# A change to a kernel

A Trainium2 kernel in raw Bass. Each change is traced through the code before it is run; then its result is given, and at the end why.

## The inputs

From the reference program:

~~~python
kernel_name = 'mk_macaron_d1_jaxref_r8_c5fa5e'
_drawn_inputs = setup_inputs
def setup_inputs(seed: int=0):
    np.random.seed(seed)
    _w = jnp.asarray
    def _L0_attn_setup():
        import jax, jax.numpy as jnp
        import numpy as np
        import math
        T = 0.28
        EPS = 1e-06
        D_MODEL = 128
        N_HEADS = 16
        D_K = D_MODEL // N_HEADS
        def compute_radius(t, epsilon):
            raw = math.sqrt(4.0 * t * math.log(1.0 / epsilon))
            return max(int(math.ceil(raw * 2.0)), 1)
        RADIUS = compute_radius(T, EPS)
        WIN = RADIUS + 1
        key = jax.random.key(seed)
        ks = jax.random.split(key, 5)
        B, S = (2, 512)
        x = jax.random.normal(ks[0], (B, S, D_MODEL), dtype=jnp.float32)
        scale = 1.0 / math.sqrt(D_MODEL)
        Wq = jax.random.normal(ks[1], (D_MODEL, D_MODEL), dtype=jnp.float32) * scale
        Wk = jax.random.normal(ks[2], (D_MODEL, D_MODEL), dtype=jnp.float32) * scale
        Wv = jax.random.normal(ks[3], (D_MODEL, D_MODEL), dtype=jnp.float32) * scale
        Wo = jax.random.normal(ks[4], (D_MODEL, D_MODEL), dtype=jnp.float32) * scale
        return {'x': x, 'Wq': Wq, 'Wk': Wk, 'Wv': Wv, 'Wo': Wo}
    _L0_attn_in = _L0_attn_setup()
    def _L0_ffn_setup():
        import jax, jax.numpy as jnp
        import numpy as np
        D = 128
        H = 512
        E = 8
        K = 2
        B, S = (4, 256)
        key = jax.random.key(seed)
        ks = jax.random.split(key, 8)
        def lin(k, fan_in, shape):
            bound = 1.0 / np.sqrt(fan_in)
            return jax.random.uniform(k, shape, jnp.float32, -bound, bound)
        return {'x': jax.random.normal(ks[0], (B, S, D), jnp.float32), 'Wg': lin(ks[1], D, (D, E)), 'bg': lin(ks[2], D, (E,)), 'W1': lin(ks[3], D, (E, D, H)), 'b1': lin(ks[4], D, (E, H)), 'W2': lin(ks[5], H, (E, H, D)), 'b2': lin(ks[6], H, (E, D))}
    _L0_ffn_in = _L0_ffn_setup()
    _d = {'L0_attn_x': _L0_attn_in['x'], 'L0_attn_Wq': _L0_attn_in['Wq'], 'L0_attn_Wk': _L0_attn_in['Wk'], 'L0_attn_Wv': _L0_attn_in['Wv'], 'L0_attn_Wo': _L0_attn_in['Wo'], 'L0_ffn_Wg': _L0_ffn_in['Wg'], 'L0_ffn_bg': _L0_ffn_in['bg'], 'L0_ffn_W1': _L0_ffn_in['W1'], 'L0_ffn_b1': _L0_ffn_in['b1'], 'L0_ffn_W2': _L0_ffn_in['W2'], 'L0_ffn_b2': _L0_ffn_in['b2']}
    _x0 = _d['L0_attn_x']
    _d['L0_attn_x'] = jax.random.normal(jax.random.fold_in(jax.random.key(seed), 1), (32, 256, 128), dtype=_x0.dtype)
    del _x0
    return _d
def setup_inputs(seed=0):
    import zlib
    import numpy as np
    out = dict(_drawn_inputs(seed))
    spreads = {}
    factors = {'L0_ffn_bg': 4.247, 'L0_ffn_b1': 8.0, 'L0_ffn_b2': 6.171}
    for name, (base, spread) in spreads.items():
        noise = np.random.default_rng([zlib.crc32(name.encode()), seed]).standard_normal(out[name].shape)
        drawn = base * np.exp(spread * noise) if base else spread * noise
        out[name] = jnp.asarray(drawn.astype(out[name].dtype))
    for name, factor in factors.items():
        out[name] = (out[name] * factor).astype(out[name].dtype)
    return out
~~~

## The kernel

This version passes the check below. Parts that the changes do not touch are left out, as marked.

~~~python
from contextlib import ExitStack
import concourse.bass as bass
from concourse import mybir
F32 = mybir.dt.float32
F16 = mybir.dt.float16
BF16 = mybir.dt.bfloat16
I32 = mybir.dt.int32
U32 = mybir.dt.uint32
ALU = mybir.AluOpType
ACT = mybir.ActivationFunctionType
X = mybir.AxisListType.X
P = 128
D = 128
E = 8
H = 512
HC = H // P
# ... lines 17 to 24 left out
J = 16
C = 4
JC = J // C
CH = 8
JH = J // CH
# ... lines 30 to 36 stand in the diff
PARTS = ((0, 1), (2, 3))
# ... lines 38 to 74 stand in the diff
    for stream in streams.values():
        for _ in stream:
            pass
class Steps:
    def __init__(self, eng, sem):
        self.eng, self.sem, self.n = eng, sem, 0
    def did(self, ins):
        ins.then_inc(self.sem, 1)
        self.n += 1
# ... lines 84 to 86 left out
class Tile:
    def __init__(self, f, p, at, first_of_part, first_in_map, n_tiles):
        self.p, self.at = p, at
# ... lines 90 to 96 stand in the diff
    G = N // (P * J)
    NP = len(PARTS)
    GROUP = P * J
    TILES = G * J
    HT = [(2 * GROUP * len(gs) - E) // SLOT_TILE + E for gs in PARTS]
    FIRST = [sum(HT[:p]) for p in range(NP)]
    IN_MAP = [sum(-(-n // LOADS) * LOADS for n in HT[:p]) for p in range(NP)]
    MAP = IN_MAP[-1] + -(-HT[-1] // LOADS) * LOADS
    NT = sum(HT)
    HT_MAX = max(HT)
    REGION = [GROUP * len(gs) + TAIL for gs in PARTS]
    SLOTS = [E * n + SPARE * SLOT_TILE for n in REGION]
    PART_OF = [p for p, gs in enumerate(PARTS) for g in gs]
# ... lines 110 to 118 stand in the diff
            return ctx.enter_context(nc.sbuf_tensor(name, shape, dt))
        def sem(name):
            return ctx.enter_context(nc.semaphore(name))
        def sems(name, n):
            return [sem(f"{name}{i}") for i in range(n)]
# ... lines 124 to 141 left out
        slots_all = sb("slots_all", [P, TILES * 2], U32)
        stats = sb("stats", [P, J // 2, 6], F32)
        rstd = sb("rstd", [P, 2, J], F32)
        var_eps = sb("var_eps", [P, 2, J], F32)
        std = sb("std", [P, 2, J], F32)
# ... lines 147 to 153 stand in the diff
        top = sb("top", [P, 2, J], F32)
        cand = sb("cand", [P, J * E], F32)
# ... lines 156 to 162 left out
        slot_base = sb("slot_base", [P, E], F32)
        slot_f = sb("slot_f", [P, J * 2], F32)
        y_in = sb("y_in", [P, J // 2, 2, D], F32)
# ... lines 166 to 173 left out
        y_sb = sb("y_sb", [P, 4, 2, D], F32)
        xsT = sb("xsT", [P, 4, 2, SLOT_TILE], F16)
        counts_i = sb("counts_i", [P, E], I32)
        n_tiles_i = sb("n_tiles_i", [P, E], I32)
        n_tiles = sb("n_tiles", [P, E], F32)
        earlier = sb("earlier", [P, (E + 1) * E], F32)
        plan_t = sb("plan_t", [P, (E + 1) * E], F32)
# ... lines 181 to 193 stand in the diff
        b2_again = score[:].rearrange("p j w h -> p (j w h)")[:, E * D:2 * E * D].bitcast(F16)[:, 0:E * D]
        b1_rows = score[:].rearrange("p j w h -> p (j w h)")[0:E * HC, 2 * E * D:2 * E * D + P]
        class PlanScratch:
            def __init__(self, p):
                e1, n, row = E + 1, HT[p], xn_flat[0:1, :]
                self.begun = row[:, 0:(e1 + 1) * n]
# ... lines 200 to 209 stand in the diff
        turn_bank = bank[4:6]
        logit_bank, rank_bank = bank[4], bank[5]
# ... lines 212 to 217 left out
        pool_step = sem("pool_step")
# ... lines 219 to 232 left out
        hi_ready = sem("hi_ready")
        hl_ready = sem("hl_ready")
# ... lines 235 to 244 stand in the diff
        keys_multiplied = sem("keys_multiplied")
        channels_added = sem("channels_added")
# ... lines 247 to 256 left out
        out_stored = sem("out_stored")
        xsT_loaded = sems("xsT_loaded", 4)
        h_done = sem("h_done")
        h_gelu = sem("h_gelu")
        h_hi = sem("h_hi")
# ... lines 262 to 273 stand in the diff
        def carry_waits(eng):
            eng.sem_inc(waits_carried)
        NORMS = [(1, 0)] + [step for g in range(G) for step in ([(1, g + 1)] if g + 1 < G else []) + [(0, g)]]
        ROUTES_BEFORE = list(range(G)) + [G + sum(kind == 0 for kind, _ in NORMS[:i]) for i in range(len(NORMS))]
# ... lines 278 to 288 left out
        def _(sp):
            sp.dma_start(x_sb[:, 0:J * D], x_v[0]).then_inc(x_loaded, DMA)
            for dst, src in ((wg_sb[:], Wg), (bg_bc[:], bg.rearrange("(o e) -> o e", o=1).to_broadcast([P, E])),
# ... lines 292 to 295 left out
                sp.dma_start(dst, src).then_inc(consts_loaded, DMA)
            for g in range(1, G):
                sp.wait_ge(x_loaded, g * DMA)
                sp.dma_start(x_sb[:, g * J * D:(g + 1) * J * D], x_v[g]).then_inc(x_loaded, DMA)
                if g == 1:
                    sp.dma_start(w_stage[:, 0:BLOCKS // 2].rearrange("p (e c) d -> p e (c d)", e=E),
# ... lines 302 to 315 stand in the diff
            def load_x(t):
# ... lines 317 to 363 stand in the diff
                               pattern=[[1, P]], channel_multiplier=-1).then_inc(pool_step, 1)
            pool.affine_select(out=window_mask[:].rearrange("p (j w) -> p j w", w=W),
                               in_=window_mask[:].rearrange("p (j w) -> p j w", w=W), compare_op=ALU.is_ge,
                               fill=LOW, base=-RADIUS, pattern=[[1, RADIUS], [1, W]],
                               channel_multiplier=0).then_inc(pool_step, 1)
            pool.affine_select(out=earlier[:].rearrange("o (e f) -> o e f", f=E),
                               in_=earlier[:].rearrange("o (e f) -> o e f", f=E), compare_op=ALU.is_gt,
                               fill=0.0, base=0, pattern=[[1, E + 1], [-1, E]],
                               channel_multiplier=0).then_inc(pool_step, 1)
            pool.iota(e_iota[:].rearrange("p (j e) -> p j e", e=E), [[0, J], [1, E]], base=0,
                      channel_multiplier=0, allow_small_or_imprecise_dtypes=True).then_inc(pool_step, 1)
            pool.iota(part_i[:], [[0, 1]], base=0, channel_multiplier=1).then_inc(pool_step, 1)
            for p in range(NP):
                pool.iota(region[:, p, :], [[REGION[p], E + 1]], base=0, channel_multiplier=0,
                          allow_small_or_imprecise_dtypes=True).then_inc(pool_step, 1)
            pool.iota(tile_no[:], [[1, HT_MAX]], base=0, channel_multiplier=0,
                      allow_small_or_imprecise_dtypes=True).then_inc(pool_step, 1)
            pool.memset(ones16[:], 1.0).then_inc(pool_step, 1)
            pool.memset(chosen[:], 0.0).then_inc(pool_step, 1)
            pool.memset(slot_base[:], 0.0).then_inc(pool_step, 1)
            pool.memset(xnT[:], 0.0).then_inc(pool_step, 1)
            pool.wait_ge(pool_step, POOL_STEPS)
# ... lines 386 to 425 stand in the diff
                    yield from scatter_rows(0, g)
# ... lines 427 to 437 stand in the diff
                act.wait_ge(var_ready, r + 1)
                act.activation(std[:, kind, :], var_eps[:, kind, :], ACT.Sqrt).then_inc(std_ready, 1)
                yield
# ... lines 441 to 447 stand in the diff
                        ins = act.activation(xn[:, j, :], xt_of[r][j], ACT.Identity,
                                             bias=shift[:, kind, j:j + 1], scale=rstd[:, kind, j:j + 1])
                    ins.then_inc(xn_ready, 1)
                    yield
            def copy_xnT(r):
                for c in range(C):
                    act.wait_ge(xn_turned, r * C + (c + 1))
# ... lines 455 to 466 stand in the diff
                act.activation(gate_exp[:], gate_exp[:], ACT.Exp).then_inc(gate_exped, 1)
                yield
            def copy_qkv(g):
                for k in range(KV):
# ... lines 471 to 474 left out
                    act.copy(qkv[:, k, lo:3 * D], turn_bank[k % 2][:, lo:3 * D]).then_inc(qkv_ready, 1)
                    if k % 2:
                        yield
            def exponentials(g, h):
                mine = score[:, h * J // 2:(h + 1) * J // 2]
                act.wait_ge(score_ready, g * 2 + (h + 1))
                act.activation(mine, mine, ACT.Exp, scale=SCORE_SCALE).then_inc(prob_ready, 1)
# ... lines 482 to 493 left out
            def round_weights(part):
                n = BLOCKS // 2
                act.wait_ge(w_loaded, 2 * DMA)
# ... lines 497 to 499 left out
            for g in range(G):
                for r in (norm_before_route(0, g), norm_before_attention(g), norm_before_route(1, g)):
                    xt_of[r] = [xt(g * J + j) for j in range(J)]
            def first_pass(g):
# ... lines 504 to 511 stand in the diff
                act.wait_ge(pool_step, POOL_STEPS)
                act.wait_ge(consts_loaded, N_CONSTS * DMA)
# ... lines 514 to 524 left out
                for kind, g in NORMS:
# ... lines 526 to 530 left out
                    else:
# ... lines 532 to 539 stand in the diff
                        act.wait_ge(plan_ready, t.n // NT * NP + t.p + 1)
                    if t.at % LOADS == 0:
                        of_these = experts_of(mybir.EngineType.Activation, t)
                    e = of_these[t.at % LOADS]
# ... lines 544 to 560 left out
        def _(pe):
            def norm(r, route_logits=False):
                for c in range(C):
                    pe.wait_ge(xn_ready, r * C + (c + 1))
                    if c >= 2:
                        pe.wait_ge(xnT_ready, r * C + (c - 1))
# ... lines 567 to 570 left out
                if route_logits:
                    pe.wait_ge(xnT_ready, (r + 1) * C)
# ... lines 573 to 587 left out
            def make_qkv(g):
                pe.wait_ge(xnT_ready, (norm_before_attention(g) + 1) * C)
# ... lines 590 to 666 left out
            def experts():
# ... lines 668 to 680 left out
                def down(t, e):
                    if t.n >= 1:
                        pe.wait_ge(y_ready, t.n)
                    for half in range(2):
                        mine = slice(half * P, (half + 1) * P)
                        for c in range(HC):
                            if half == 0 and c % 2 == 0:
                                pe.wait_ge(h_split, 2 * t.n + (c // 2 + 1))
                            at = (e * HC + (c + E * HC)) * (2 * D)
# ... lines 690 to 699 left out
                earlier_tile = None
                for t in ALL_TILES:
                    if t.begins_late:
                        yield from down(*earlier_tile)
                    if t.at == 0:
                        pe.wait_ge(plan_ready, t.n // NT * NP + t.p + 1)
# ... lines 706 to 711 left out
                    earlier_tile = (t, e)
# ... lines 713 to 715 left out
        def _(dve):
            st, at = Steps(dve, norm_step), Steps(dve, attend_step)
            def statistics(r, t0, kind):
                if r:
                    dve.wait_ge(norm_ready, r)
                carry_waits(dve)
# ... lines 722 to 728 left out
                dve.tensor_scalar(var_eps[:, kind, :], spread[:, :, 2], 1.0 / D, LN_EPS, ALU.mult, ALU.add).then_inc(var_ready, 1)
# ... lines 730 to 733 left out
                dve.scalar_tensor_tensor(out=shift[:, kind, :], in0=mean, scalar=-1.0,
                                         in1=rstd[:, kind, :], op0=ALU.mult, op1=ALU.mult).then_inc(norm_ready, 1)
                yield
            def per_e(ap):
# ... lines 738 to 748 stand in the diff
                base = region[:, p, 0:E] if g == PARTS[p][0] else slot_base[:]
                dve.wait_ge(logits_ready, q + 1)
                st.did(dve.tensor_tensor(per_e(logits[:]), per_e(logit_bank[:, 0:J * E]),
                                         bg_bc[:].rearrange("p (o e) -> p o e", o=1).to_broadcast([P, J, E]), ALU.add))
# ... lines 753 to 770 left out
                dve.tensor_tensor(per_e(chosen[:, 0:J * E]), onehot[:, :, 0, :], onehot[:, :, 1, :],
                                  ALU.add).then_inc(chosen_ready, 1)
                st.did(dve.tensor_tensor(gate_exp[:, :, 0:E], per_e(logits[:]), bc_e(top[:, 0, :]), ALU.subtract))
                st.settle()
                dve.tensor_tensor(gate_exp[:, :, E], top[:, 1, :], top[:, 0, :], ALU.subtract).then_inc(gate_diff, 1)
# ... lines 776 to 787 left out
                dve.tensor_copy(slots_all[:, g * (J * 2):(g + 1) * (J * 2)], slot_f[:]).then_inc(slots_ready, 1)
# ... lines 789 to 795 left out
                st.did(dve.tensor_scalar(mine2[:, :, 0], gate_inv[:], 0.5 / WS, None, ALU.mult))
                st.did(dve.scalar_tensor_tensor(out=mine2[:, :, 1], in0=gate_exp[:, :, E], scalar=0.5 / WS,
                                                in1=gate_inv[:], op0=ALU.mult, op1=ALU.mult))
# ... lines 799 to 805 stand in the diff
                            ins = dve.scalar_tensor_tensor(out=xt(g * J + j), in0=y_in[:, j % (J // 2), k, :],
                                                           scalar=gates[:, at:at + 1],
                                                           in1=xt(g * J + j), op0=ALU.mult, op1=ALU.add)
# ... lines 809 to 812 left out
                    ins.then_inc(combined, 1)
# ... lines 814 to 818 left out
            def attention(g):
                HJ = J // 2
                prod_of = (0, 1, 0, 1, 0, 1, 1, 0)
                def multiply_keys(c):
                    lo = c * JH
                    dve.wait_ge(qkv_ready, g * KV + (RADIUS + (c + 1) * JH))
                    if 2 <= c < 6:
                        dve.wait_ge(channels_added, g * C + (c - 1))
# ... lines 827 to 841 left out
                def take_scores(c):
                    n = JH * W
                    dve.wait_ge(channels_added, g * C + (c + 1))
                    dve.tensor_tensor(score[:, c * JH:(c + 1) * JH].rearrange("p j w h -> p (j w) h"),
                                      score_bank[c % 2][:, 0:n * HEADS].rearrange("p (n h) -> p n h", h=HEADS),
                                      window_mask[:, c * n:(c + 1) * n].rearrange("p (n o) -> p n o", o=1)
                                      .to_broadcast([P, n, HEADS]), ALU.add).then_inc(scores_taken, 1)
                    yield
                def subtract_max(h):
                    mine = score[:, h * HJ:(h + 1) * HJ]
                    if h == 0:
                        dve.wait_ge(scores_taken, (g + 1) * C)
# ... lines 854 to 931 left out
            def split_weights(part):
                n = BLOCKS // 2
                dve.wait_ge(w_rounded, 2)
                dve.scalar_tensor_tensor(out=w_hl[:, part * n:(part + 1) * n, 1, :], in0=w_stage[:, part * n:(part + 1) * n, :],
                                         scalar=WS, in1=w_hl[:, part * n:(part + 1) * n, 0, :],
                                         op0=ALU.mult, op1=ALU.subtract).then_inc(w_split, 1)
# ... lines 938 to 941 left out
            def plan(f, p):
# ... lines 943 to 950 stand in the diff
                did(dve.tensor_copy(n_tiles[:], n_tiles_i[:]))
# ... lines 952 to 965 left out
                did(dve.tensor_reduce(m.map_f[:, 0, :], m.mine_w.rearrange("o (e n) -> o n e", n=n), X, ALU.add))
                did(dve.scalar_tensor_tensor(out=tile_row[:, cols], in0=tile_no[:, 0:n], scalar=float(SLOT_TILE),
                                             in1=m.map_f[:, 0, :], op0=ALU.mult, op1=ALU.add))
# ... lines 969 to 985 stand in the diff
                st.settle()
# ... lines 987 to 989 left out
                dve.wait_ge(consts_loaded, N_CONSTS * DMA)
                dve.wait_ge(b2_rounded, 2)
                lo = slice(B2_LO, B2_LO + 1)
                dve.scalar_tensor_tensor(out=b2_hl[lo, :], in0=b2_stage[lo, :], scalar=WS, in1=b2_again[lo, :],
                                         op0=ALU.mult, op1=ALU.subtract).then_inc(w_split, 1)
                yield
# ... lines 996 to 1003 stand in the diff
                    yield from plan(0, p)
# ... lines 1005 to 1007 left out
                for kind, g in NORMS:
                    if kind == 1:
                        yield from combine(0, g)
                        dve.wait_ge(combined, (g + 1) * C)
                        yield from statistics(norm_before_attention(g), g * J, 1)
# ... lines 1013 to 1020 stand in the diff
                    yield from combine(1, g)
            def experts():
                def split_h(t, b):
                    u = 2 * t.n + b
                    dve.wait_ge(h_hi, u + 1)
                    dve.tensor_tensor(h_hl[:, t.par, 1, 2 * b:2 * b + 2, :], h_f[:, u % H_BANKS],
                                      h_hl[:, t.par, 0, 2 * b:2 * b + 2, :], ALU.subtract).then_inc(h_split, 1)
# ... lines 1028 to 1034 stand in the diff
                        take_y(ALL_TILES[t.n - 1])
                        yield
# ... lines 1037 to 1063 left out
~~~

## The check

Each version is built for the chip and then run in the instruction-level simulator with its race detector on. The run must end, and the outputs must be finite and agree with the reference within bounds. A version can fail by a data race, a semaphore race, a deadlock, NaN or inf, wrong values, a read of memory that it has not written, or a refusal by the build. The simulator fills memory that was never written with NaN and refuses most reads of bytes that still belong to an earlier tile.

## Change 1, to the kernel above

~~~diff
--- before.py
+++ after.py
@@ -30,7 +30,11 @@
 KV = J + RADIUS
 SLOT_TILE = 256
 SPARE = 8
-TAIL = 2 * SLOT_TILE
+TAIL = SLOT_TILE
+ROW = 288
+Q = 4
+JQ = J // Q
+IDS = 8
 Y_LAG = 2
 AHEAD = 3
 DMA = 16
@@ -38,37 +42,11 @@
 LOADS = 4
 BURST = 4
 B2_LO = 32
-PE_ORDER = (
-    "nnnnnnnnnnnnnnnnnnneeeeeeennnneennnneeeeeeeeneeeeeeeeeeeenneeeeeeeeeeeeeeeeeeeeeeeeeeeeeeeeeeeeeeeeeenneeeennn"
-    "neeeeeeeeeneeeeeeeeeeeeeeeeeeeeeeeeeeeeeeeeeeeeeeeeeeeeeeeeeeeeeeeeeeeeeeeeeeeeeeeeeeeeeeeeeeeeeeeeeeeeeeeeeee"
-    "eeeeeeeeeeeeeeeeeeeeeeeeeeeeeeeeeeeeeeeeeeeeeeeeeeeeeeeeeeeeeennenneeneneeneeeneeneneeaaaaneneeaaaaneneeneenee"
-    "eeeeeeeaaaeeeeneeeeneeeeaaaaeeeeneeeeneaaeeeaaaaeaaaaeaaaeeeaaaaaaaeaaaeeeaaaaanenenenananananannnanaanannnann"
-    "nnaaanaaaaaaaaaaaaaaaaaaaaaaaaaaaaaaaaaaaannaannaannnnnnnnananananaannannannnnnaaaeaaaaeaeaeeaaaaeeaaaaeaaeeae"
-    "eeeeeeeeeaaaaannaannaananaaaaaaanaaanenenenaaaaaaneneeaaneneeneeeeeeeeeeeeennaannaennnnaaaaeeeeeeaeeeeaaneeeaa"
-    "aaaaeaeaaaeeeaaaaaaaeaeeeeaaaaaaaaaeaaeeaeeeeeeeeennenneennnneeeeeeeeeeeeneeeeeeeeeeeeeeeeeeeeeeeeeeeeeeeeeeee"
-    "eeeeeeeeeeeeeeeeeeeeeeeeeeeeeeeeeeeeeeeeeeeeeeeeeeeeeeeeeeeeeeeeeeeeeeeeeeeeeeeeeeeeeeeeeeeeeeeeeeeeeeeeeeeeee"
-    "eeeeeeeeeeeeeeeeeeeeeeeeeeeeeeeeeeeeeeeeeeeeeeeeeeeeeeeeeeeeeeeeeeeeeeeee"
-)
-DVE_ORDER = (
-    "nnnnnnnnnnnnnnnnnnnnnnnnnnneneeenneeneeeneeneneennneeeneeeeeeeeeeeeeeeeeeeeeeeeeeeeeeeeeeeeeenneeneeneeneneenn"
-    "eeneeeeeeeeeeeeeeeeeeeeeeeeeeeeeeeeeeeeeeeeeeeeeeeeeeeeeeeeeeeeeeeeeeeeeeneeeeeeeeeeeeneeeeeeeeeeeeneeeeeeeeee"
-    "eeneeneeneeeneeneeeeeneeeeeeaeaeenaaaaeenannaaaeaeaeenaeeaeeeaeaeeaeeeaeeeaeaaeeaeeeaaaeeeaaeaaaaeeaaeaaaaeeaa"
-    "eaaeeeaaaannanaaaannnannaannnnaaaaaaaaaaaaaaaaaaanaaaaaaannaaaaananaaannaaaaaanananaanananananannnnaaaaaaaeaaa"
-    "eenaaaeeeaaaneeneeeneeaaeeaanaaaaaaaaannaeeaeaaaaaeeaaaeaeeaeeaeeneeaaaaeeaaeaeanaeeaneennneeaaeaeaeananaaeeaa"
-    "eaaaaeeeeaaaeaaaeanneeeneeeeneeneeneeeneeeneneenneeeeneeeeeeeeeeeeeeeeeeeeeeeeeeeeeeeeeeeeeeeeeeeeeeeeeeeeneee"
-    "eeeeeeeeeneeeeeeeeeeeeneeeeeeeeeeeeneeeeeeeeeeeeneeeeeeeeeeeeneeeeeeeeeeeeneeeeeeeeeeeneeeeeeeeeeeeeeeeeeeeeee"
-    "ennnnnnnn"
-)
-ACT_ORDER = (
-    "nnnnnnnnnnnnnnnnnnnnnnnnnnnenennnnnnennnneeeeeeeneenennnneeeeeeeeeeeeeeeeeeeeeennenennneeeeeeneeeeeeeeeeeeeeee"
-    "eeeeeeeeeeeeeeeeeeeeeeeeeeeeeeeeeeeeeeeeeeeeeeeeeeeeeeeeeeeeenennnneeennnnenenenenenenenennenenenenaeeeennneee"
-    "eneenneenaaeaeeenaaeeaaeennnnnanannnnnnnnnnnnnnnnnnaaaaaaaannnnnnnaannnnnnnnnnnnnnnnnnnnnnnnnaneaaeaeeeaeaeeee"
-    "eennnnnnnannannanannnennennenenneeeeannnnnnennnneeeeaaaeeneeeaaeeeaaeaeaeenennnnnnennneeeneeeeeeneeeeeeeeeeeee"
-    "eeeeeeeeeeeeeeeeeeeeeeeeeeeeeeeeeeeeeeeeeeeeeeeeeeeeeeeeeeeeeeeeeeeeeeeeeeeeeeeeeeeeeeeeeeeeeee"
-)
-POOL_ORDER = (
-    "ssssssssggggggggggsggggsssggssssgggggggggggggggg"
-)
+PE_ORDER = ""
+DVE_ORDER = ""
+ACT_ORDER = ""
+POOL_ORDER = ""
+SP_ORDER = ""
 def take_turns(order, **streams):
     for name in order:
         next(streams[name], None)
@@ -90,7 +68,7 @@
         self.in_map = first_in_map[p] + at
         self.n = f * n_tiles + first_of_part[p] + at
         self.ring, self.par = self.n % 4, self.n % 2
-        self.begins_late = f > 0 and at == 0
+        self.begins_late = self.n > 0 and at == 0
 def macaron(nc, x, Wq, Wk, Wv, Wo, Wg, bg, W1, b1, W2, b2, out):
     B, S, _ = x.shape
     N = B * S
@@ -110,9 +88,10 @@
     LOW_SEQ = S // J
     MAX_GROUPS = max(len(gs) for gs in PARTS)
     ALL_TILES = [Tile(f, p, at, FIRST, IN_MAP, NT) for f in range(2) for p in range(NP) for at in range(HT[p])]
-    x_sorted = [nc.dram_tensor(f"x_sorted{p}", [SLOTS[p], 2 * D], F16, kind="Internal").ap() for p in range(NP)]
-    y_rows = [nc.dram_tensor(f"y_rows{p}", [HT[p] * SLOT_TILE, D], F32, kind="Internal").ap() for p in range(NP)]
+    x_sorted = [nc.dram_tensor(f"x_sorted{p}", [SLOTS[p], ROW], F16, kind="Internal").ap() for p in range(NP)]
+    y_pairs = nc.dram_tensor("y_pairs", [2 * N + 1, D], F32, kind="Internal").ap()
     x_v = x.flatten_outer_dims().rearrange("(g p j) d -> g p (j d)", p=P, j=J)
+    y_v = y_pairs[0:2 * N, :].rearrange("(g p r) d -> g p (r d)", p=P, r=2 * J)
     out_v = out.flatten_outer_dims().rearrange("(g p j) d -> g p (j d)", p=P, j=J)
     with ExitStack() as ctx:
         def sb(name, shape, dt):
@@ -147,7 +126,7 @@
         shift = sb("shift", [P, 2, J], F32)
         xn = sb("xn", [P, J, D], F32)
         xnT = sb("xnT", [P, J, D + 2], F32)
-        hl = sb("hl", [P, 2, J // 2, 2 * D], F16)
+        hl = sb("hl", [P, 2, JQ, 2, ROW], F16)
         o_sb = sb("o_sb", [P, 2, JH, D], F32)
         oT = sb("oT", [P, 2, JH, P], F32)
         logits = sb("logits", [P, J * E], F32)
@@ -181,13 +160,13 @@
         tile_start = sb("tile_start", [P, E + 1], F32)
         region = sb("region", [P, NP, E + 1], F32)
         row_off = sb("row_off", [P, E + 1], F32)
-        row_jump = sb("row_jump", [P, E], F32)
-        y_row = sb("y_row", [P, TILES * 2], U32)
+        row_ids = sb("row_ids", [P, TILES * 2], I32)
+        tile_ids = sb("tile_ids", [P, IDS, 2, 2], F16)
         tile_no = sb("tile_no", [1, HT_MAX], F32)
         tile_expert = sb("tile_expert", [1, MAP], I32)
         tile_row = sb("tile_row", [1, MAP], I32)
-        row_ends = sb("row_ends", [1, NP * E], I32)
-        no_rows = sb("no_rows", [P, TAIL // P * 2 * D], F16)
+        row_ends = sb("row_ends", [1, 2 * NP * E], I32)
+        no_rows = sb("no_rows", [P, TAIL // P, ROW], F16)
         xn_flat = xn[:].rearrange("p j d -> p (j d)")
         w_stage = qkv[:].rearrange("p s c -> p (s c)")[:, 0:BLOCKS * P].rearrange("p (n d) -> p n d", d=P)
         b2_stage = score[:].rearrange("p j w h -> p (j w h)")[:, 0:E * D]
@@ -200,10 +179,6 @@
                 self.mine = row[:, (e1 + 1) * n:(2 * e1 + 1) * n]
                 self.mine_w = row[:, (2 * e1 + 1) * n:(3 * e1 + 1) * n]
                 self.map_f = row[:, (3 * e1 + 1) * n:(3 * e1 + 3) * n].rearrange("o (k n) -> o k n", k=2)
-                pairs = len(PARTS[p]) * J * 2
-                self.jumps = [xn_flat[:, k * pairs * (E - 1):(k + 1) * pairs * (E - 1)]
-                              .rearrange("p (n e) -> p n e", e=E - 1) for k in range(2)]
-                self.y_row_f = xn_flat[:, 2 * pairs * (E - 1):2 * pairs * (E - 1) + pairs]
         bank = [ctx.enter_context(nc.psum_tensor(f"bank{i}", [P, 512], F32)) for i in range(8)]
         H_BANKS = 3
         y_bank = bank[3][:, 0:2 * D].rearrange("p (i d) -> p i d", i=2)
@@ -235,10 +210,9 @@
         slots_ready = sem("slots_ready")
         rows_scattered = sems("rows_scattered", 2)
         plan_ready = sem("plan_ready")
-        rows_ready = sem("rows_ready")
         ends_ready = sem("ends_ready")
         tails_cleared = sems("tails_cleared", NP)
-        y_gathered = sems("y_gathered", C)
+        y_loaded = sems("y_loaded", C)
         combined = sem("combined")
         qkv_done = sem("qkv_done")
         qkv_ready = sem("qkv_ready")
@@ -262,12 +236,13 @@
         h_split = sem("h_split")
         y_done = sem("y_done")
         y_ready = sem("y_ready")
-        y_stored = sems("y_stored", 4)
+        y_scattered = sems("y_scattered", 4)
+        ids_loaded = sems("ids_loaded", IDS)
         waits_carried = sem("waits_carried")
         norm_step = sem("norm_step")
         attend_step = sem("attend_step")
         N_CONSTS = 9
-        POOL_STEPS = 18 + NP
+        POOL_STEPS = 21 + NP
         SCATTERS = J * DMA
         def xt(t, n=1):
             return x_sb[:, t * D:(t + n) * D]
@@ -302,14 +277,15 @@
                                  W1.rearrange("e d h -> d e h")).then_inc(w_loaded, DMA)
                     sp.dma_start(w_stage[:, BLOCKS // 2:].rearrange("p (e c) d -> p e c d", e=E),
                                  W2.rearrange("e (c p) d -> p e c d", p=P)).then_inc(w_loaded, DMA)
-            def clear_tails(p):
-                sp.wait_ge(ends_ready, p + 1)
+            def clear_tails(f, p):
+                sp.wait_ge(ends_ready, f * NP + p + 1)
                 for e in range(E):
-                    row = sp.value_load(row_ends[0:1, p * E + e:p * E + e + 1], min_val=0, max_val=SLOTS[p] - TAIL)
-                    sp.dma_start(x_sorted[p][bass.ds(row, TAIL), :].rearrange("(p i) c -> p (i c)", p=P),
+                    at = (f * NP + p) * E + e
+                    row = sp.value_load(row_ends[0:1, at:at + 1], min_val=0, max_val=SLOTS[p] - TAIL)
+                    sp.dma_start(x_sorted[p][bass.ds(row, TAIL), :].rearrange("(p i) c -> p i c", p=P),
                                  no_rows[:]).then_inc(tails_cleared[p], DMA)
             def rows_sorted(f, p):
-                sp.wait_ge(tails_cleared[p], (1 + E) * DMA)
+                sp.wait_ge(tails_cleared[p], (1 + (f + 1) * E) * DMA)
                 sp.wait_ge(plan_ready, f * NP + p + 1)
                 for r in range(2):
                     sp.wait_ge(rows_scattered[r], (f * G + PARTS[p][-1] + 1) * SCATTERS)
@@ -317,47 +293,59 @@
                 row = sp.value_load(tile_row[0:1, t.in_map:t.in_map + 1], min_val=0, max_val=SLOTS[t.p] - SLOT_TILE)
                 if t.n >= 4:
                     sp.wait_ge(h_done, 2 * (t.n - 3))
-                sp.dma_start_transpose(out=xsT[:, t.ring], in_=x_sorted[t.p][bass.ds(row, SLOT_TILE), :]
+                sp.dma_start_transpose(out=xsT[:, t.ring], in_=x_sorted[t.p][bass.ds(row, SLOT_TILE), 0:2 * D]
                                        ).then_inc(xsT_loaded[t.ring], DMA)
-            def store_y(t):
-                sp.wait_ge(y_ready, t.n + 1)
-                sp.dma_start(y_rows[t.p][t.at * SLOT_TILE:(t.at + 1) * SLOT_TILE, :].rearrange("(i p) d -> p i d", i=2),
-                             y_sb[:, t.ring]).then_inc(y_stored[t.ring], DMA)
+                if t.n >= IDS:
+                    sp.wait_ge(y_scattered[t.ring], (t.n - IDS) // 4 * (2 * DMA) + 2 * DMA)
+                sp.dma_start(tile_ids[:, t.n % IDS], x_sorted[t.p][bass.ds(row, SLOT_TILE), 2 * D:2 * D + 2].rearrange("(i p) c -> p i c", i=2)
+                             ).then_inc(ids_loaded[t.n % IDS], DMA)
             sp.wait_ge(pool_step, POOL_STEPS)
             for p in range(NP):
-                sp.dma_start(x_sorted[p][E * REGION[p]:, :].rearrange("(n p i) c -> p n (i c)", p=P, i=TAIL // P),
-                             no_rows[:].rearrange("p (o c) -> p o c", o=1).to_broadcast([P, SPARE * SLOT_TILE // TAIL, TAIL // P * 2 * D])
-                             ).then_inc(tails_cleared[p], DMA)
-            stored = 0
-            for t in ALL_TILES:
-                if t.at == 0:
-                    if t.n < NT:
-                        clear_tails(t.p)
-                    if t.begins_late:
-                        for earlier_tile in ALL_TILES[stored:t.n]:
-                            store_y(earlier_tile)
-                        stored = t.n
-                    rows_sorted(t.n // NT, t.p)
-                load_x(t)
-                if t.n - stored >= Y_LAG + AHEAD:
-                    store_y(ALL_TILES[stored])
-                    stored += 1
-            for t in ALL_TILES[stored:]:
-                store_y(t)
-            for g in range(G):
-                sp.wait_ge(combined, (G + g + 1) * C)
-                sp.dma_start(out_v[g], xt(g * J, J)).then_inc(out_stored, DMA)
+                sp.dma_start(x_sorted[p][E * REGION[p]:, :].rearrange("(p n) c -> p n c", p=P),
+                             no_rows[:, 0:1, :].to_broadcast([P, SPARE * SLOT_TILE // P, ROW])).then_inc(tails_cleared[p], DMA)
+            def tiles():
+                for t in ALL_TILES:
+                    if t.at == 0:
+                        clear_tails(t.n // NT, t.p)
+                        rows_sorted(t.n // NT, t.p)
+                    load_x(t)
+                    yield
+            def load_y(f, g):
+                p = PART_OF[g]
+                if g == PARTS[p][0]:
+                    for s in range(4):
+                        sp.wait_ge(y_scattered[s], 2 * DMA * len(range(s, f * NT + FIRST[p] + HT[p], 4)))
+                for c in range(C):
+                    use = (f * G + g) * C + c
+                    if use >= 2:
+                        sp.wait_ge(combined, use - 1)
+                    sp.dma_start(y_in[:, c % 2 * JC:(c % 2 + 1) * JC].rearrange("p j k d -> p (j k d)"),
+                                 y_v[g][:, c * (2 * JC * D):(c + 1) * (2 * JC * D)]).then_inc(y_loaded[c], DMA)
+                    yield
+            def results():
+                for f in range(2):
+                    for g in range(G):
+                        yield from load_y(f, g)
+                        if f:
+                            sp.wait_ge(combined, (G + g + 1) * C)
+                            sp.dma_start(out_v[g], xt(g * J, J)).then_inc(out_stored, DMA)
+                            yield
+            take_turns(SP_ORDER, t=tiles(), y=results())
             sp.wait_ge(out_stored, G * DMA)
         @block.gpsimd
         def _(pool):
             pool.memset(no_rows[:], 0.0).then_inc(pool_step, 1)
+            pool.memset(hl[:], 0.0).then_inc(pool_step, 1)
             pool.memset(ident[:], 0.0).then_inc(pool_step, 1)
             pool.memset(before16[:], 1.0).then_inc(pool_step, 1)
             pool.memset(window_mask[:], 0.0).then_inc(pool_step, 1)
             pool.memset(earlier[:], 1.0).then_inc(pool_step, 1)
             pool.memset(b2_hl[:], 0.0).then_inc(pool_step, 1)
             pool.memset(ones_b2[:], 1.0).then_inc(pool_step, 1)
-            pool.wait_ge(pool_step, 7)
+            pool.iota(row_ids[:].rearrange("p (g r) -> p g r", g=G), [[2 * GROUP, G], [1, 2 * J]], base=0,
+                      channel_multiplier=2 * J).then_inc(pool_step, 1)
+            pool.wait_ge(pool_step, 9)
+            pool.memset(no_rows[:].bitcast(I32)[:, :, D:D + 1], 2 * N).then_inc(pool_step, 1)
             pool.affine_select(out=ident[:], in_=ident[:], compare_op=ALU.not_equal, fill=1.0, base=0,
                                pattern=[[-1, P]], channel_multiplier=1).then_inc(pool_step, 1)
             pool.affine_select(out=before16[:], in_=before16[:], compare_op=ALU.is_gt, fill=0.0, base=0,
@@ -386,40 +374,30 @@
             def scatter_rows(f, g):
                 q, p = f * G + g, PART_OF[g]
                 pool.wait_ge(slots_ready, q + 1)
-                for half in range(2):
-                    pool.wait_ge(hl_ready, 2 * q + half + 1)
+                for c in range(Q):
+                    pool.wait_ge(hl_ready, Q * q + c + 1)
                     carry_waits(pool)
-                    for i in range(J):
-                        at = g * (J * 2) + half * J + i
+                    for i in range(2 * JQ):
+                        at = g * (J * 2) + c * (2 * JQ) + i
                         pool.indirect_dma_start(
-                            out=x_sorted[PART_OF[g]],
+                            out=x_sorted[p],
                             out_offset=bass.IndirectOffsetOnAxis(ap=slots_all[:, at:at + 1], axis=0),
-                            in_=hl[:, half, i // 2, :], in_offset=None).then_inc(rows_scattered[half], DMA)
+                            in_=hl[:, c % 2, i // 2, i % 2, :], in_offset=None).then_inc(rows_scattered[c % 2], DMA)
                         if (f or p) and (i + 1) % BURST == 0:
-                            pool.wait_ge(rows_scattered[half], q * SCATTERS + (i + 1) * DMA)
+                            pool.wait_ge(rows_scattered[c % 2], q * SCATTERS + (c // 2 * (2 * JQ) + i + 1) * DMA)
                             carry_waits(pool)
-                    yield
-            def gather_y(f, g):
-                p = PART_OF[g]
-                if g == PARTS[p][0]:
-                    pool.wait_ge(rows_ready, f * NP + p + 1)
-                    for s in range(4):
-                        pool.wait_ge(y_stored[s], DMA * len(range(s, f * NT + FIRST[p] + HT[p], 4)))
-                for c in range(C):
-                    use = (f * G + g) * C + c
-                    if use >= 2:
-                        pool.wait_ge(combined, use - 1)
+                            if i + 1 < 2 * JQ:
+                                yield
+                    yield
+            def scatter_y():
+                for t in ALL_TILES:
+                    pool.wait_ge(ids_loaded[t.n % IDS], (t.n // IDS + 1) * DMA)
+                    pool.wait_ge(y_ready, t.n + 1)
                     carry_waits(pool)
-                    for j in range(c * JC, (c + 1) * JC):
-                        for k in range(2):
-                            at = g * (J * 2) + j * 2 + k
-                            pool.indirect_dma_start(
-                                out=y_in[:, j % (J // 2), k, :], out_offset=None, in_=y_rows[p],
-                                in_offset=bass.IndirectOffsetOnAxis(ap=y_row[:, at:at + 1], axis=0)
-                            ).then_inc(y_gathered[c], DMA)
-                        if (f == 0 or p + 1 < NP) and 2 * (j + 1) % BURST == 0:
-                            pool.wait_ge(y_gathered[c], ((f * G + g) * JC + j % JC + 1) * (2 * DMA))
-                            carry_waits(pool)
+                    for i in range(2):
+                        pool.indirect_dma_start(
+                            out=y_pairs, out_offset=bass.IndirectOffsetOnAxis(ap=tile_ids[:, t.n % IDS, i, :].bitcast(U32), axis=0),
+                            in_=y_sb[:, t.ring, i, :], in_offset=None).then_inc(y_scattered[t.ring], DMA)
                     yield
             def scatters():
                 for g in range(G):
@@ -427,11 +405,7 @@
                 for kind, g in NORMS:
                     if kind == 0:
                         yield from scatter_rows(1, g)
-            def gathers():
-                for f in range(2):
-                    for g in range(G):
-                        yield from gather_y(f, g)
-            take_turns(POOL_ORDER, s=scatters(), g=gathers())
+            take_turns(POOL_ORDER, s=scatters(), y=scatter_y())
         @block.scalar
         def _(act):
             def norm(r, kind):
@@ -441,7 +415,7 @@
                 if r >= 1:
                     act.wait_ge(xn_turned, r * C)
                 if r >= 1:
-                    act.wait_ge(hl_ready, 2 * ROUTES_BEFORE[r])
+                    act.wait_ge(hl_ready, Q * ROUTES_BEFORE[r])
                 act.wait_ge(norm_ready, r + 1)
                 for c in range(C):
                     for j in range(c * JC, (c + 1) * JC):
@@ -455,12 +429,13 @@
                     act.copy(xnT[:, c * JC:(c + 1) * JC, 1:1 + P],
                              turn_bank[c % 2][:].rearrange("p (j n) -> p j n", n=P)).then_inc(xnT_ready, 1)
                     yield
-            def copy_hi(r, q):
+            def copy_hi(r, q, quarters):
                 act.wait_ge(xn_ready, (r + 1) * C)
-                for half in range(2):
-                    if q:
-                        act.wait_ge(rows_scattered[half], q * SCATTERS)
-                    act.copy(hl[:, half, :, 0:D], xn[:, half * (J // 2):(half + 1) * (J // 2), :]).then_inc(hi_ready, 1)
+                for c in quarters:
+                    if q or c >= 2:
+                        act.wait_ge(rows_scattered[c % 2], q * SCATTERS + c // 2 * (2 * JQ * DMA))
+                    act.copy(hl[:, c % 2, :, :, 0:D], xn[:, c * JQ:(c + 1) * JQ, :].rearrange("p j (o d) -> p j o d", o=1)
+                             .to_broadcast([P, JQ, 2, D])).then_inc(hi_ready, 1)
                     yield
             def gate_exponentials(q):
                 act.wait_ge(gate_diff, q + 1)
@@ -504,8 +479,9 @@
                 r = norm_before_route(0, g)
                 yield from norm(r, 0)
                 yield from copy_xnT(r)
-                yield from copy_hi(r, g)
+                yield from copy_hi(r, g, (0, 1))
                 yield from gate_exponentials(g)
+                yield from copy_hi(r, g, (2, 3))
             def norms():
                 act.wait_ge(b1_turned, 1)
                 act.copy(b1_cols[:], rank_bank[:, 0:E * HC]).then_inc(b1_ready, 1)
@@ -532,8 +508,9 @@
                         r = norm_before_route(1, g)
                         yield from norm(r, 0)
                         yield from copy_xnT(r)
-                        yield from copy_hi(r, G + g)
+                        yield from copy_hi(r, G + g, (0, 1))
                         yield from gate_exponentials(G + g)
+                        yield from copy_hi(r, G + g, (2, 3))
             def experts():
                 for t in ALL_TILES:
                     if t.at == 0:
@@ -738,11 +715,15 @@
                 return ap.rearrange("p (j e) -> p j e", e=E)
             def bc_e(ap):
                 return ap.rearrange("p (j o) -> p j o", o=1).to_broadcast([P, J, E])
-            def low_halves(q):
-                for half in range(2):
-                    dve.wait_ge(hi_ready, 2 * q + half + 1)
-                    dve.tensor_tensor(hl[:, half, :, D:2 * D], xn[:, half * (J // 2):(half + 1) * (J // 2), :],
-                                      hl[:, half, :, 0:D], ALU.subtract).then_inc(hl_ready, 1)
+            def low_halves(q, quarters):
+                for c in quarters:
+                    dve.wait_ge(hi_ready, Q * q + c + 1)
+                    dve.tensor_tensor(hl[:, c % 2, :, :, D:2 * D],
+                                      xn[:, c * JQ:(c + 1) * JQ, :].rearrange("p j (o d) -> p j o d", o=1).to_broadcast([P, JQ, 2, D]),
+                                      hl[:, c % 2, :, :, 0:D], ALU.subtract)
+                    at_id = q % G * (J * 2) + c * (2 * JQ)
+                    dve.tensor_copy(hl[:, c % 2].bitcast(I32)[:, :, :, D:D + 1], row_ids[:, at_id:at_id + 2 * JQ]
+                                    .rearrange("p (j k o) -> p j k o", k=2, o=1)).then_inc(hl_ready, 1)
                     yield
             def route(f, g):
                 q, p = f * G + g, PART_OF[g]
@@ -799,7 +780,7 @@
                 yield
             def combine(f, g, chunks=range(C)):
                 for c in chunks:
-                    dve.wait_ge(y_gathered[c], (f * G + g + 1) * (2 * JC * DMA))
+                    dve.wait_ge(y_loaded[c], (f * G + g + 1) * DMA)
                     for k in range(2):
                         for j in range(c * JC, (c + 1) * JC):
                             at = g * (J * 2) + 2 * j + k
@@ -943,8 +924,8 @@
                 did, e1, n, m = planned, E + 1, HT[p], PlanScratch(p)
                 start, cols = region[:, p, :], slice(IN_MAP[p], IN_MAP[p] + n)
                 st.settle()
-                if f == 0:
-                    dve.tensor_copy(row_ends[:, p * E:(p + 1) * E], slot_base[0:1, :]).then_inc(ends_ready, 1)
+                ends = (f * NP + p) * E
+                dve.tensor_copy(row_ends[:, ends:ends + E], slot_base[0:1, :]).then_inc(ends_ready, 1)
                 did(dve.tensor_tensor(plan_t[:, 0:E], slot_base[:], start[:, 0:E], ALU.subtract))
                 did(dve.tensor_scalar(counts_i[:], plan_t[:, 0:E], float(SLOT_TILE - 1), None, ALU.add))
                 did(dve.tensor_scalar(n_tiles_i[:], counts_i[:], SLOT_TILE.bit_length() - 1, None, ALU.logical_shift_right))
@@ -969,17 +950,6 @@
                 did(dve.tensor_reduce(m.map_f[:, 1, :], m.begun[:, n:E * n].rearrange("o (e n) -> o n e", n=n), X, ALU.add))
                 dve.tensor_copy(tile_expert[:, cols], m.map_f[:, 1, :]).then_inc(plan_ready, 1)
                 yield
-                pairs = len(PARTS[p]) * J * 2
-                mine = slice(PARTS[p][0] * J * 2, PARTS[p][0] * J * 2 + pairs)
-                did(dve.tensor_tensor(row_jump[:], row_off[:, 1:], row_off[:, 0:E], ALU.subtract))
-                did(dve.tensor_tensor(m.jumps[0], slots_all[:, mine].rearrange("p (n o) -> p n o", o=1).to_broadcast([P, pairs, E - 1]),
-                                      start[:, 1:E].rearrange("p (o e) -> p o e", o=1).to_broadcast([P, pairs, E - 1]), ALU.is_ge))
-                did(dve.tensor_tensor(m.jumps[1], m.jumps[0], row_jump[:, 0:E - 1].rearrange("p (o e) -> p o e", o=1)
-                                      .to_broadcast([P, pairs, E - 1]), ALU.mult))
-                did(dve.tensor_reduce(m.y_row_f, m.jumps[1], X, ALU.add))
-                dve.scalar_tensor_tensor(out=y_row[:, mine], in0=slots_all[:, mine], scalar=row_off[:, 0:1], in1=m.y_row_f,
-                                         op0=ALU.subtract, op1=ALU.subtract).then_inc(rows_ready, 1)
-                yield
             def norms():
                 dve.wait_ge(pool_step, POOL_STEPS)
                 st.did(dve.tensor_scalar(part_i[:], part_i[:], LOW_SEQ - 1, None, ALU.bitwise_and))
@@ -996,8 +966,9 @@
                 def first_pass(g):
                     dve.wait_ge(x_loaded, (g + 1) * DMA)
                     yield from statistics(norm_before_route(0, g), g * J, 0)
-                    yield from low_halves(g)
+                    yield from low_halves(g, (0, 1))
                     yield from route(0, g)
+                    yield from low_halves(g, (2, 3))
                 for p, gs in enumerate(PARTS):
                     for g in gs:
                         yield from first_pass(g)
@@ -1013,8 +984,9 @@
                     else:
                         dve.wait_ge(attn_added, (g + 1) * CH)
                         yield from statistics(norm_before_route(1, g), g * J, 0)
-                        yield from low_halves(G + g)
+                        yield from low_halves(G + g, (0, 1))
                         yield from route(1, g)
+                        yield from low_halves(G + g, (2, 3))
                         if g == PARTS[PART_OF[g]][-1]:
                             yield from plan(1, PART_OF[g])
                 for g in range(G):
@@ -1028,7 +1000,7 @@
                 def take_y(t):
                     dve.wait_ge(y_done, t.n + 1)
                     if t.n >= 4:
-                        dve.wait_ge(y_stored[t.ring], t.n // 4 * DMA)
+                        dve.wait_ge(y_scattered[t.ring], t.n // 4 * (2 * DMA))
                     dve.tensor_copy(y_sb[:, t.ring], y_bank).then_inc(y_ready, 1)
                 for t in ALL_TILES:
                     if t.begins_late:
~~~

### Trace

1. The diff in order.
- Constants: `TAIL` 512→256, new `ROW`, `Q`, `JQ`, `IDS`. The four order strings become `""`, and `SP_ORDER = ""` is new.
- `begins_late` becomes `self.n > 0 and at == 0`.
- DRAM: `x_sorted` rows widen to 288 F16; `y_rows` becomes `y_pairs` [2N+1, D] with the view `y_v`.
- SBUF: `hl` is reshaped to quarters; `row_ids` and `tile_ids` replace `row_jump` and `y_row`; `row_ends` doubles; `no_rows` changes shape; the jump scratch goes.
- Semaphores: `rows_ready` goes; `y_gathered`→`y_loaded`, `y_stored`→`y_scattered`, `ids_loaded` x8 are new. `POOL_STEPS` gains 3.
- SP: `clear_tails` runs for both passes, `load_x` also loads ids, `store_y` goes, `load_y` is new, and the two streams go through `take_turns`.
- Pool: new memsets and an iota, scatter by quarters, `gather_y` replaced by `scatter_y`.
- ACT and DVE: `copy_hi` and `low_halves` by quarters around `route`; `combine` waits `y_loaded`; the `rows_ready` tail of `plan` goes; `take_y` waits `y_scattered`.

2. Sizes. N = 32·256 = 8192, GROUP = 2048, G = 4, TILES = 64, NP = 2. HT = (8192−8)//256 + 8 = 39 per part, NT = 78. `hl` goes from 2·8·256·2 = 8192 bytes to 2·4·2·288·2 = 9216. `no_rows` goes from 2048 to 1152. `row_ids` takes the 512 bytes of `y_row`; `tile_ids` adds 64. Net growth is a few hundred bytes, so space is not the question.

3. Do the setup counts agree? Before `pool.wait_ge(pool_step, 9)` stand eight memsets (`no_rows`, `hl`, `ident`, `before16`, `window_mask`, `earlier`, `b2_hl`, `ones_b2`) and one iota: 9. New increments are the `hl` memset, the iota and the id memset: 3, matching 18→21. `no_rows[:].bitcast(I32)[:, :, D:D + 1]` is I32 column 128 of 144, byte 512, which is F16 column 256 = 2D. It is written after the zero memset is waited for. Closed.

4. `hl` quarters. Are reuses ordered? Quarter 2 of q=0 in `copy_hi` waits `rows_scattered[0]` ≥ 0 + 1·(8·16) = 128, which is what quarter 0's eight scatters give. Quarter 0 of q=1 waits 256 = SCATTERS = 16·16. Pool waits `hl_ready` ≥ 4q+c+1, and DVE increments once per quarter on the id copy, behind the subtract on the same queue, which the Trainium skill's PSUM page calls strict FIFO. Operands have at most three free dimensions: [4, 2, 128] with a step of 0 on the source. The quarter handshake itself closes.

5. Spare area: `x_sorted[p][E * REGION[p]:, :]` has 8·256 = 2048 rows, split "(p n)" with n = 16, against `no_rows[:, 0:1, :]` broadcast 16 times. `tails_cleared` first gets 16, then 8·16 per pass, and `rows_sorted` waits (1+8)·16 = 144 for f=0 and 272 for f=1. The counts agree.

6. Tail: REGION = 2·2048 + 256 = 4352; up to 4096 rows plus a 256-row clear fit. The id slice written by `tile_ids[:, t.n % IDS]` is [P, 2, 2] F16, 4 bytes per row, bitcast to one U32 offset. Unused rows carry id 2N = 16384, the extra row of `y_pairs`. Several such rows in one scatter repeat an index; the Trainium skill's DMA page says one writer's data stays, and that row is outside `y_v`, so no value depends on it.

7. The empty orders. `take_turns` runs `for name in order: next(streams[name], None)`, then `for stream in streams.values(): for _ in stream: pass`. With `""` the first loop does nothing. The second drains each generator wholly, in keyword order. So instructions are emitted stream after stream, and an in-order queue sees all of the first stream before any of the second.

8. Pool: `take_turns(POOL_ORDER, s=scatters(), y=scatter_y())`. `scatters()` emits `scatter_rows(0, g)` and then `scatter_rows(1, g)` for every g. Only then comes the first `scatter_y` instruction. `scatter_rows(1, 0)` has q = 4 and opens with `pool.wait_ge(slots_ready, 5)`.

9. Who gives the fifth `slots_ready`? It is incremented in DVE's `route`, once per call. The fifth is `route(1, 0)`. In DVE's `norms` generator the loop over `NORMS` starts at (1, 0): `yield from combine(0, g)` with g = 0, before any kind-0 step reaches `route(1, 0)`. Within one generator the order is fixed whatever the interleaving. `combine(0, 0)` opens with `dve.wait_ge(y_loaded[c], (f * G + g + 1) * DMA)`: `y_loaded[0]` ≥ 16.

10. Who gives `y_loaded[0]`? Only `load_y` on SP. `load_y(0, 0)` first waits, for s = 0..3, `y_scattered[s]` ≥ 32·len(range(s, 39, 4)): for s = 0 this is 32·10 = 320. Those increments come only from `scatter_y` on Pool, which stands behind `scatter_rows(1, 0)`. The circle is Pool → DVE `route(1, 0)` → SP `load_y` → Pool. Can any other line raise `y_scattered`? No printed line does; the old `y_stored` was raised by SP's `store_y`, which is removed.

11. SP alone, as a second test. `t=tiles()` is drained before `y=results()`. Tile 8 in `load_x` has t.n = 8 ≥ IDS and waits `y_scattered[0]` ≥ (0)//4·32 + 32 = 32, again from `scatter_y`. Even past that, tile 39·2 = 78 calls `rows_sorted(1, 0)`, needing f=1 scatters that need `combine(0, ...)`, which needs `load_y` behind it on the same queue. A second circle.

12. Do other streams escape it? The `take_turns` calls of PE, DVE and ACT are left out, but the Pool circle uses only generator-internal order on DVE and the printed calls on Pool and SP, so no unseen order can open it. Removed waits such as `rows_ready` went with their consumer.

13. Weighing. The quarter reuse, counts, space and ids hold in the part that runs. Repeated writes to row 2N could be questioned by a race detector, but no `scatter_y` ever starts, so that is never met. The stall is certain on every schedule: Pool stands at `slots_ready` ≥ 5, DVE can never get past `y_loaded[0]` ≥ 16, and SP stops at tile 8 at the latest. The forecast is a deadlock.

Verdict before the run: it deadlocks (chance of passing: 3 in 100).

### Result

The version deadlocked.

~~~text
DeadlockException: Deadlock detected!
simulate(): machine quiescent with 34 timeline(s) still parked — deadlock:
  core 0 I-13571: parked on SemWait { wait: SyncWait { sync_type: semaphore, id: 112, ant_name: Some("xn_ready"), wait_mode: sem_ge_imm, wait_value: Some(17), wait_reg: None }, receive_overhead_ns: 29 }
  core 0 I-40760: parked on SemWait { wait: SyncWait { sync_type: semaphore, id: 129, ant_name: Some("y_loaded0"), wait_mode: sem_ge_imm, wait_value: Some(16), wait_reg: None }, receive_overhead_ns: 7 }
[cut]
~~~

## Trying a fix

Steps 7 to 10 found it: the message's DVE wait for y_loaded0 at 16 is `combine(0, 0)`, and the wait for xn_ready at 17 is likely PE's fifth norm behind it. Steps 8 and 11 give two circles that the empty orders close. All five orders need phases.

~~~diff
--- before.py
+++ after.py
@@ -43,12 +43,14 @@
 BURST = 4
 B2_LO = 32
-PE_ORDER = ""
-DVE_ORDER = ""
-ACT_ORDER = ""
-POOL_ORDER = ""
-SP_ORDER = ""
+PE_ORDER = "NEN" + ("a" * 48 + "NN") * 3 + "a" * 48 + "NEN"
+DVE_ORDER = "NEN" + "ANN" * 3 + "ANEN"
+ACT_ORDER = DVE_ORDER
+POOL_ORDER = "s" * 24 + "y" * 78 + "s" * 32 + "y" * 78
+SP_ORDER = "t" * 78 + "y" * 16 + "t" * 78
 def take_turns(order, **streams):
     for name in order:
-        next(streams[name], None)
+        for mark in streams[name.lower()]:
+            if mark or name.islower():
+                break
     for stream in streams.values():
         for _ in stream:
@@ -410,4 +412,6 @@
         def _(act):
             def norm(r, kind):
+                if r >= G:
+                    yield True
                 act.wait_ge(var_ready, r + 1)
                 act.activation(std[:, kind, :], var_eps[:, kind, :], ACT.Sqrt).then_inc(std_ready, 1)
@@ -452,4 +456,6 @@
                         yield
             def exponentials(g, h):
+                if g and h == 0:
+                    yield True
                 mine = score[:, h * J // 2:(h + 1) * J // 2]
                 act.wait_ge(score_ready, g * 2 + (h + 1))
@@ -515,4 +521,6 @@
                 for t in ALL_TILES:
                     if t.at == 0:
+                        if t.n == NT:
+                            yield True
                         act.wait_ge(plan_ready, t.n // NT * NP + t.p + 1)
                     if t.at % LOADS == 0:
@@ -538,4 +546,6 @@
         def _(pe):
             def norm(r, route_logits=False):
+                if r >= G:
+                    yield True
                 for c in range(C):
                     pe.wait_ge(xn_ready, r * C + (c + 1))
@@ -680,4 +690,6 @@
                         yield from down(*earlier_tile)
                     if t.at == 0:
+                        if t.n == NT:
+                            yield True
                         pe.wait_ge(plan_ready, t.n // NT * NP + t.p + 1)
                     if t.at % LOADS == 0:
@@ -799,4 +811,6 @@
                 return bass.AP(a.tensor, a.offset, [list(a.ap[0]), [3 * D, JH], [3 * D, W]] + inner)
             def attention(g):
+                if g:
+                    yield True
                 HJ = J // 2
                 prod_of = (0, 1, 0, 1, 0, 1, 1, 0)
@@ -978,4 +992,5 @@
                         yield from split_weights(1)
                 for kind, g in NORMS:
+                    yield True
                     if kind == 1:
                         yield from combine(0, g)
@@ -991,4 +1006,5 @@
                             yield from plan(1, PART_OF[g])
                 for g in range(G):
+                    yield True
                     yield from combine(1, g)
             def experts():
@@ -1006,4 +1022,6 @@
                     if t.begins_late:
                         take_y(ALL_TILES[t.n - 1])
+                        if t.n == NT:
+                            yield True
                         yield
                     split_h(t, 0)
~~~

Each engine now follows one sequence: first routes, 78 tiles, attention and norms group by group, 78 tiles, final combine. Pool's 24 and 32 yields and SP's 16 follow from printed loops, so both circles open. The main risk is PE's 48 attention yields per group: the printed old order holds about 192 such letters, and that code is left out. Hidden generators may lack the assumed form, and the scatters that repeat row 2N have never been run. Chance of passing: 50 in 100.

The patched version failed with a data race.

~~~text
RaceCondition: Single-core race (core 0)
WRITE(y_pairs) without proper synchronization with prior op WRITE(y_pairs) that updates y_scattered2 to 48, but this WRITE only waited on y_scattered2 >= 32. Both are SDMA packets (numbered per (queue, engine) ring, over the whole run, in the order their producers registered them): prior is packets on SWDGE queue 0 (qPoolDynamic) engines 13,14,15 (#140 on engine 0); current is packets on SWDGE queue 0 (qPoolDynamic) engines 0,1,2,3,4,5,6,7,8,9,10,11,12,13,14,15 (#141 on engine 0): the two DMAs spray these bytes over their engines differently (or the simulator does not know which engine moves w [cut]
[cut]
~~~

### A second try, on top of the first

The deadlock no longer shows; a fault that it hid does. Two `scatter_y` DMAs write the same bytes of `y_pairs`: the prior, seen on engines 13, 14 and 15, raises y_scattered2 to 48, and the current one, on all 16, waited only for 32. Ring 2 gets 16 + 16 from tile 2, so 48 is the first half of tile 6. Each token pair has its own row, so the shared row is likely 2N, which every unused slot carries: a part-filled half and then an empty one. The loop issues halves and tiles without waiting, and queue order does not order two writes, least of all across engines. Distinct ids in `no_rows` would still repeat between tiles. A repair has to complete each scatter before the next; a wait after each covers halves, tiles and parts alike.

~~~diff
--- before.py
+++ after.py
@@ -401,4 +401,6 @@
                             out=y_pairs, out_offset=bass.IndirectOffsetOnAxis(ap=tile_ids[:, t.n % IDS, i, :].bitcast(U32), axis=0),
                             in_=y_sb[:, t.ring, i, :], in_offset=None).then_inc(y_scattered[t.ring], DMA)
+                        pool.wait_ge(y_scattered[t.ring], t.n // 4 * (2 * DMA) + (i + 1) * DMA)
+                        carry_waits(pool)
                     yield
             def scatters():
~~~

Each tile adds 32 to its ring, so tile 6 waits for 48 and then 64, and no two scatters are in flight together. The wait needs only the DMA just issued, so it opens no circle. The SP and DVE counts stay as they are. Row 2N still repeats inside one scatter, which the detector may object to, and the later phases, with the assumed 48 attention yields, may not have run yet. Chance of passing: 62 in 100.

The patched version passed the check.

The run confirms both patches together, not each hunk alone; the patched version was not run on a chip. The waits cure the race that the detector reported: any two scatters may share row 2N. Nothing reads that row, since `y_v` ends before it, so the waits order writes on which no output depends. They give up overlap between scatters, and the phases give up the interleaving of tiles with attention. "A repair has to complete each scatter before the next" is false: separate spare rows per scatter, through `y_pairs` and the ids, would also do. "All five orders need phases" is too strict as well: a finer interleaving that puts no wait ahead of what it needs would also do. The 48 attention yields and the hidden generators' form were guesses at left-out lines.

## Why change 1 failed

The first rule comes from `take_turns` and the waits, with the skill's strict FIFO for the Pool and DVE queues: a wait must not stand ahead, on its own queue, of what raises its semaphore, even through other engines. Before the change the filled `POOL_ORDER` put the first-pass gathers ahead of the second-pass scatters that depend on them, and SP issued its DMAs in one written order without `take_turns`.

The second fault has another rule: two DMAs that write the same bytes need a completion wait between them. Within one ring a later write is not ordered after an earlier write, and nothing is ordered across engines. Before the change each tile's `store_y` wrote its own rows of `y_rows`, so no two tiles of a pass shared one; the common id 2N took that away.

A chip would hang too on the first fault: the skill's hang page names unsatisfiable semaphore waits as a cause.

The trace in hindsight. The forecast was right, for the real cause. Steps 7 to 10 decided it, and they hold.

Recounted: HT 39, NT 78, 320 for `y_scattered[0]`, 32 at tile 8, `POOL_STEPS` plus 3. Step 12 noted the left-out `take_turns` calls and did not rest on them.

Step 6 looked at repeats of id 2N inside one scatter and at the values. Once the queues moved, the detector objected to two scatters instead. Step 13's doubt about that row was thus well placed, although the failing version never got that far. In the patched version the id can still repeat inside one scatter, and the check let that pass. The patched version leaves the lines of steps 4 and 5 as they are, and it passed the simulator.

To carry over. When a change alters how several instruction streams are interleaved on in-order queues, lay out each queue in its new order and look for a wait that needs something later on the same queue, through other engines too. With an empty order string each queue is whole streams, one after another. When unused slots share one spare row, look also for two scatters in flight that both write it, even if nothing reads it.
